# A change to a kernel

A Trainium2 kernel in Tile. Each change is traced through the code before it is run; then its result is given, and at the end why.

## The inputs

From the reference program:

~~~python
kernel_name = 'mk_xattn_ffn_d1_seqx_r4_3b9cda'
~~~

The reference program's inputs, by name, type and shape:

~~~text
x: float32 [8, 256, 512]
ctx_2048: float32 [8, 256, 512]
mask_Bx1x2048_fk1: float32 [8, 1, 512]
L0_xattn_Wq: float32 [256, 256]
L0_xattn_bq: float32 [256]
L0_xattn_Wk: float32 [256, 256]
L0_xattn_bk: float32 [256]
L0_xattn_Wv: float32 [256, 256]
L0_xattn_bv: float32 [256]
L0_ffn_router_w: float32 [8, 512]
L0_ffn_shared_gate: float32 [352, 512]
L0_ffn_shared_up: float32 [352, 512]
L0_ffn_shared_down: float32 [512, 352]
L0_ffn_w_gate: float32 [8, 352, 512]
L0_ffn_w_up: float32 [8, 352, 512]
L0_ffn_w_down: float32 [8, 512, 352]
~~~

## The kernel

This version passes the check below. Parts that the changes do not touch are left out, as marked.

~~~python
from collections import deque
from contextlib import ExitStack
# ... lines 3 to 12 stand in the diff
PSUM = bass.MemoryType.PSUM
P = 128
B, C, T = 8, 256, 512
HEADS, HD = 16, 16
E, I = 8, 352
NKC = T // P
ICH = [(0, 128), (128, 128), (256, 96)]
BIG = 1.0e6
# ... lines 21 to 26 stand in the diff
    tc: tile.TileContext,
    x: bass.AP,
    src: bass.AP,
    mask: bass.AP,
    Wq: bass.AP,
    bq: bass.AP,
    Wk: bass.AP,
    bk: bass.AP,
    Wv: bass.AP,
    bv: bass.AP,
    router_w: bass.AP,
    shared_gate: bass.AP,
    shared_up: bass.AP,
    shared_down: bass.AP,
    w_gate: bass.AP,
    w_up: bass.AP,
    w_down: bass.AP,
    out: bass.AP,
):
    nc = tc.nc
    ctx.enter_context(tc.manual_schedule())
    def pool(name, bufs, **kw):
        return ctx.enter_context(tc.tile_pool(name=name, bufs=bufs, **kw))
    const = pool("const", 1)
    wts = pool("wts", 1)
    one = pool("one", 1)
# ... lines 53 to 59 stand in the diff
    turn = [0]
    def evacuate(dst, ps):
        turn[0] ^= 1
        if turn[0]:
            nc.vector.tensor_copy(dst, ps)
        else:
            nc.scalar.copy(dst, ps)
    S = {}
    def load_batch(b, queues=None):
        q1, q2 = queues or (nc.sync, nc.sync)
        xt = two.tile([P, 2, T], F32, tag="x", name=f"x{b}")
        q1.dma_start(out=xt, in_=x[b].rearrange("(h p) t -> p h t", p=P))
        mb = one.tile([P, T], F32, tag="mb", name=f"mb{b}")
        q2.dma_start(out=mb, in_=mask[b, 0].partition_broadcast(P))
        ct = one.tile([P, 2, T], F32, tag="ctx", name=f"ctx{b}")
# ... lines 75 to 81 stand in the diff
    load_batch(0, (nc.sync, nc.scalar))
    wk_nat, wv_nat = load_square(Wk), load_square(Wv)
    ident = const.tile([P, P], F32, name="ident")
# ... lines 85 to 91 stand in the diff
        for a in range(2):
            row = NG * side + 2 * a
            nc.scalar.dma_start(out=bnat[row : row + 2, :, a, :], in_=by_group[a])
    alpha = const.tile([P, 2, 2, NG // 2], F32, name="alpha")
    beta = const.tile([P, 2, 2], F32, name="beta")
    mine = const.tile([P, 2], F32, name="mine")
    pt = ps_m.tile([P, 2, 2, NG // 2], F32, tag="mm", name="pt")
    nc.tensor.transpose(
        pt.rearrange("p s a c -> p (s a c)"), bnat.rearrange("r j a d -> r (j a d)"), ident[: 2 * NG, : 2 * NG]
    )
    nc.vector.tensor_scalar(alpha[:, 0], pt[:, 0], 0.25, None, ALU.mult)
    nc.vector.tensor_copy(alpha[:, 1], pt[:, 1])
    for a in range(2):
        r = HD * (1 - a)
        R0, R1, R2 = (rowis[:, r + i : r + i + 1] for i in range(3))
        nc.vector.tensor_reduce(mine[:, a : a + 1], rowis[:, HD * a : HD * a + HD], AX.X, ALU.add)
        nc.vector.tensor_scalar(beta[:, 0, a : a + 1], R0, -BIG, None, ALU.mult)
        nc.vector.tensor_add(beta[:, 1, a : a + 1], R0, R1)
        for R, big in ((R1, -BIG), (R0, BIG)):
            nc.vector.scalar_tensor_tensor(
                alpha[:, 0, a], R.to_broadcast([P, 2]), big, alpha[:, 0, a], ALU.mult, ALU.add
            )
        nc.vector.tensor_sub(alpha[:, 1, a], alpha[:, 1, a], R1.to_broadcast([P, 2]))
        nc.vector.tensor_add(beta[:, 1, a : a + 1], beta[:, 1, a : a + 1], R2)
    mhalf = const.tile([P, 1], F32, name="mhalf")
    nc.gpsimd.memset(mhalf, -0.5)
# ... lines 118 to 129 stand in the diff
    def turn_square(nat):
        pt = ps_m.tile([P, 2, 2, P], F32, tag="mm", name="pt")
        for kc in range(2):
            for oh in range(2):
                nc.tensor.transpose(pt[:, kc, oh, :], nat[:, oh, kc * P : (kc + 1) * P], ident)
        return pt.rearrange("p k o c -> p k (o c)")
    guT = wts.tile([P, E, 2, NKC, I], BF16, name="guT")
    dT = wts.tile([P, E, 3, T], BF16, name="dT")
# ... lines 138 to 144 stand in the diff
            nc.tensor.transpose(pt[:, kc, :], nat[:, kc * P : (kc + 1) * P], ident[:E, :E])
        nc.vector.tensor_copy(sguT[:, 1, :, I:], pt)
# ... lines 147 to 153 stand in the diff
                for kc in range(NKC):
                    nc.tensor.transpose(pt[:, kc, :n], nat[:n, kc * P : (kc + 1) * P], ident[:n, :n])
# ... lines 156 to 162 stand in the diff
                for ic, (i0, n) in enumerate(ICH):
                    nc.tensor.transpose(pt[:n, ic, :], nat[:, i0 : i0 + n], ident)
                cols = slice(hc * P, (hc + 1) * P)
                evacuate(dst[:, 0:2, cols], pt[:, 0:2, :])
                evacuate(dst[: ICH[2][1], 2, cols], pt[: ICH[2][1], 2, :])
            return go
        def of(gate, up, down, gu, d):
            for m, W in ((0, gate), (1, up)):
                for ic in range(3):
                    yield lambda W=W, m=m, ic=ic: up_rows(W, gu[:, m], ic)
            for hc in range(NKC):
                yield lambda hc=hc: down_rows(down, d, hc)
        todo = []
        for ex in [None] + list(range(E)):
            if ex is None:
                todo += of(shared_gate, shared_up, shared_down, sguT, sdT)
            else:
                todo += of(w_gate[ex], w_up[ex], w_down[ex], guT[:, ex], dT[:, ex])
        ahead = deque()
        def one_more():
            while todo and len(ahead) < 3:
                ahead.append(todo.pop(0)())
            ahead.popleft()()
        return [(0.5, one_more)] * len(todo)
    def norm_stats(row):
        mv = four.tile([P, 2], F32, tag="mv", name="mv")
        st = two.tile([P, 6], F32, tag="st", name="st")
        nc.vector.bn_stats(st, row)
        nc.vector.bn_aggr(mv, st)
        ve = two.tile([P, 1], F32, tag="ve", name="ve")
        nc.vector.tensor_scalar(ve, mv[:, 1:2], EPS, None, ALU.add)
# ... lines 194 to 196 left out
    def mask_context(b):
        s = S[b]
        for i in range(2):
            nc.gpsimd.tensor_mul(s["ctx"][:, i, :], s["ctx"][:, i, :], s["mb"])
    def start_stats(b, i):
        s = S[b]
        s["stats", i] = norm_stats(s["x"][:, i, :])
    def start_norm(b, engine):
        s = S[b]
        s["xm"] = xm = one.tile([P, 2, T], F32, tag="xm", name=f"xm{b}")
        for i in range(2):
            mv, rs = s["stats", i]
            nc.vector.tensor_scalar(xm[:, i, :], s["x"][:, i, :], mv[:, 0:1], rs, ALU.subtract, ALU.mult)
        for i in range(2):
            engine.tensor_mul(xm[:, i, :], xm[:, i, :], s["mb"])
    def project_v(b, only=None):
        if only in (None, 0):
            V = two.tile([P, 4, HEADS // 2, 3, HD], F32, tag="V", name=f"V{b}")
            nc.gpsimd.memset(V[:, :, :, 1, :].rearrange("p s h d -> p (s h) d"), 1.0)
            S[b]["V"] = V
        V = S[b]["V"]
        ct = S[b]["ctx"]
        by_pair = lambda t: t.rearrange("p (h o d) -> p o h d", o=2, d=HD)
        for sc in range(4) if only is None else [only]:
            ps = ps_m.tile([P, C], F32, tag="mm", name="psv")
            for kc in range(2):
                nc.tensor.matmul(
                    ps, ct[:, kc, sc * P : (sc + 1) * P], WvT[:, kc, :], start=(kc == 0), stop=(kc == 1)
                )
            for odd in range(2):
                nc.vector.scalar_tensor_tensor(
                    V[:, sc, :, 2 * odd, :],
                    by_pair(bvb)[:, odd], mcol[:, b * 4 + sc : b * 4 + sc + 1], by_pair(ps)[:, odd],
                    ALU.mult, ALU.add,
# ... lines 231 to 241 stand in the diff
                )
                EXTRA[G + a, side] = t
    def project_qk(G, side):
        b, g = divmod(G, NG)
        W, rhs = ((WqT, S[b]["xm"]), (WkT, S[b]["ctx"]))[side]
        ps = ps_m.tile([P, T], F32, tag="mm", name="psk" if side else "psq")
        for kc in range(2):
            nc.tensor.matmul(
                ps, W[:, kc, g // 2].rearrange("p j a d -> p (j a d)"), rhs[:, kc, :],
                start=(kc == 0), stop=(kc == 1),
            )
        for a in range(2):
            t = four.tile([P, T], F32, tag="qk"[side], name=f"{'qk'[side]}{G + a}")
            nc.vector.scalar_tensor_tensor(
                t, ps, mine[:, a : a + 1], EXTRA.pop((G + a, side)), ALU.mult, ALU.add
            )
            QK.setdefault(G + a, []).append(t)
    def row_max(G, tci, half, tag="s1"):
        q, k = QK[G]
        ps = ps_s.tile([P, 2, T], F32, tag=tag, name=tag)
        for jj in range(2):
            r = slice(32 * (2 * half + jj), 32 * (2 * half + jj) + 32)
            nc.tensor.matmul(ps[:, jj, :], q[r, tci * P : (tci + 1) * P], k[r, :], start=True, stop=True)
        c0 = 64 * half + HD * (1 - G % 2) + 2
        nc.vector.reduce_max(NM[G % 2][:, tci, c0 : c0 + 33 : 32], ps, axis=AX.X)
    def take_max(G):
        q, _ = QK[G]
        ps = ps_m.tile([P, T], F32, tag="mm", name="psn")
        for tci in range(NSTEP):
            nc.tensor.transpose(ps[:, tci * P : (tci + 1) * P], NM[G % 2][:, tci, :], ident)
        nc.vector.tensor_sub(q, q, ps)
    ET = {}
    def exp_scores(G, sc, half):
        q, k = QK[G]
        if (G, sc) not in ET:
            ET[G, sc] = {}
        ps = ps_s.tile([P, 2, T], F32, tag="s2", name="s2")
        for jj in range(2):
            r = slice(32 * (2 * half + jj), 32 * (2 * half + jj) + 32)
            nc.tensor.matmul(ps[:, jj, :], k[r, sc * P : (sc + 1) * P], q[r, :], start=True, stop=True)
        e = three.tile([P, 2, T], F32, tag="e", name="e")
        nc.scalar.activation(e, ps, AF.Exp)
        ET[G, sc][half] = e
    AVT = {}
    def attend(G, sc):
        b, g = divmod(G, NG)
        V = S[b]["V"]
        if sc == 0:
            AVT[G] = ps_av.tile([P, T], F32, tag="av", name="av")
        et = ET.pop((G, sc))
# ... lines 292 to 300 left out
    def divide_copy(G):
        u = one.tile([P, T], F32, tag="u", name=f"u{G}")
        nc.scalar.copy(u, AVT.pop(G))
        UT[G] = u
    OT = {}
    def divide(G):
        b, g = divmod(G, NG)
        u = UT.pop(G)
        ps = ps_m.tile([P, NSTEP, P], F32, tag="mm", name="psd")
        for tci in range(NSTEP):
            nc.tensor.transpose(ps[:, tci, :], u[:, tci * P : (tci + 1) * P], ident)
        if g % 2 == 0:
            OT[b, g // 2] = one.tile([P, NSTEP, 2, 4, HD], F32, tag="O", name=f"O{G}")
        blocks = ps.rearrange("p c (h k d) -> p (c h) k d", k=4, d=HD)
        rd = two.tile([P, 2 * NSTEP, 2, 1], F32, tag="rd16", name="rd")
        nc.vector.reciprocal(rd[:, :, :, 0], blocks[:, :, 1:3, 0])
        m = mcol[:, 4 * b : 4 * b + 4].rearrange("p (c o) -> p c o", o=1)
        by_c = rd.rearrange("p (c h) o x -> p c (h o x)", h=2)
        nc.vector.tensor_mul(by_c, by_c, m.to_broadcast([P, NSTEP, 4]))
        for o in range(2):
            nc.vector.tensor_mul(
                OT[b, g // 2][:, :, g % 2, o::2, :],
                ps.rearrange("p c (h k d) -> p c h k d", k=4, d=HD)[:, :, :, 3 * o, :],
                rd.rearrange("p (c h) o x -> p c h o x", h=2)[:, :, :, o, :].to_broadcast([P, NSTEP, 2, HD]),
            )
    def residual(b, tt):
        s = S[b]
        ps = ps_m.tile([P, T], F32, tag="mm", name="psx")
# ... lines 329 to 335 stand in the diff
        S[b]["tstats", tt] = norm_stats(S[b]["acc", tt])
    def token_norm(b, tt):
        s = S[b]
        acc = s["acc", tt]
        mv, rs = s.pop(("tstats", tt))
        xn = one.tile([P, T], F32, tag="rd", name="xn")
# ... lines 342 to 361 stand in the diff
        def logits():
            ps = ps_m.tile([P, 2, E], F32, tag="mm", name="psr")
            for tt in range(2):
                nc.tensor.transpose(ps[:, tt, :], S[b]["logT"][:, tt * P : (tt + 1) * P], ident[:E, :E])
            t["w"] = sm("w")
            nc.vector.tensor_copy(t["w"], ps)
        def shift():
            w, m = t["w"], sm("m", 1)
            nc.vector.reduce_max(m[:, :, 0], w, axis=AX.X)
            nc.vector.tensor_sub(w, w, wide(m))
            nc.scalar.activation(w, w, AF.Exp)
        def weights():
            w, m = t["w"], sm("m", 1)
            nc.vector.reduce_sum(m[:, :, 0], w, axis=AX.X)
            nc.vector.reciprocal(m, m)
            nc.vector.tensor_mul(w, w, wide(m))
# ... lines 378 to 384 stand in the diff
        def first(i):
            first, hit = sm("first", 1), t[i]
            nc.vector.reduce_max(first[:, :, 0], hit, axis=AX.X)
            nc.vector.tensor_tensor(hit, hit, wide(first), ALU.is_equal)
            if i == 0:
                t["left"] = sm("left")
# ... lines 391 to 405 stand in the diff
        def product(ps, m, ic, more=0):
            i0, n = ICH[ic]
            n += more
            xT = get()
            for kc in range(NKC):
                nc.tensor.matmul(
                    ps, gu[:, m, kc, i0 : i0 + n], xT[:, kc, :], start=(kc == 0), stop=(kc == NKC - 1)
                )
        def whole(m):
            t[m] = ps_m.tile([P, 2, C], F32, tag="mm", name="pg" if m == 0 else "pu")
        def gate():
            th = two.tile([P, 2, C], F32, tag="th", name="th")
# ... lines 418 to 424 stand in the diff
            if m == 0:
                t["gu"] = ps_m.tile([P, 2, C], F32, tag="mm", name="pgu")
            product(t["gu"][:n, m, :], m, 2) if e is not None or m == 0 else product(t["gu"][: n + E, m, :], m, 2, E)
        def last():
            th = two.tile([P, C], F32, tag="th", name="th")
            nc.scalar.activation(th[:n, :], t["gu"][:n, 0, :], AF.Tanh, scale=0.5)
            nc.vector.scalar_tensor_tensor(hs[e][:n, 2, :], th[:n, :], 1.0, t["gu"][:n, 1, :], ALU.add, ALU.mult)
            if e is None:
                S[b]["logT"] = logT = one.tile([E, C], F32, tag="logT", name="logT")
                nc.scalar.copy(logT, t["gu"][n : n + E, 1, :])
        def part(m, ic, *more):
            def go():
                if ic == 0:
                    whole(m)
                product(t[m][:, ic, :], m, ic)
# ... lines 440 to 448 stand in the diff
        ps = ps_m.tile([P, T], F32, tag="mm", name="psy")
        for ic, (i0, n) in enumerate(ICH):
            nc.tensor.matmul(
                ps, h[:n, ic, tt * P : (tt + 1) * P], d[:n, ic, :], start=(ic == 0), stop=(ic == 2)
            )
        acc = s["acc", tt]
        scale = 0.5 if e is None else s["comb"][:, tt, e : e + 1]
        nc.vector.scalar_tensor_tensor(acc, ps, scale, acc, ALU.mult, ALU.add)
    def ffn_units(b):
        hs = {}
        def gu_of(e):
            if e is None:
                return gate_up(lambda: S[b]["xT"], sguT, F32, "s", hs, e, b)
            return gate_up(lambda: S[b]["xTb"], guT[:, e], BF16, "", hs, e, b)
        def down_of(e):
            d = sdT if e is None else dT[:, e]
            cost = 2.6 if e is None else 0.66
# ... lines 466 to 501 stand in the diff
            for a in range(2):
                by_row = pt[:, kc, :].rearrange("p (c a j d) -> p c a j d", c=2, a=2, j=4)[:, :, a]
                at = dst[:, kc, :, :, a, :]
                if scale == 1.0:
                    nc.scalar.copy(at, by_row)
                else:
                    nc.scalar.mul(at, by_row, scale)
# ... lines 509 to 515 stand in the diff
    nc.tensor.transpose(pt, mnat, ident[: B * 4, : B * 4])
# ... lines 517 to 522 stand in the diff
        if r % 2 == 1 and r < 8:
            project_v(0, r // 2)
        if r == 7:
            take_max(0)
        if r == 0:
# ... lines 528 to 588 stand in the diff
                    mask_context(b + 1)
                if g == 1 and h in (2, 3) and b + 1 < B:
                    start_stats(b + 1, h - 2)
                if g == 1 and h == 5 and b + 1 < B:
# ... lines 593 to 616 stand in the diff
    "L0_ffn_router_w", "L0_ffn_shared_gate", "L0_ffn_shared_up", "L0_ffn_shared_down",
    "L0_ffn_w_gate", "L0_ffn_w_up", "L0_ffn_w_down",
]
_OUTS = [((B, C, T), "float32")]
def kernel(**inputs):
    import numpy as _np
    import concourse.bacc as _bacc
    import concourse.tile as _tile
    from concourse import mybir as _mybir
    from concourse.bass_utils import run_bass_kernel_spmd as _run
    nc = _bacc.Bacc("TRN2", target_bir_lowering=False, num_devices=1)
    arrays, args = {}, []
    for name in _INS:
        a = _np.ascontiguousarray(inputs[name])
        arrays[f"in_{name}_dram"] = a
        args.append(nc.dram_tensor(f"in_{name}_dram", a.shape, _mybir.dt.from_np(a.dtype), kind="ExternalInput").ap())
    for i, (shape, dtype) in enumerate(_OUTS):
        dt = _mybir.dt.from_np(_np.dtype(dtype))
        args.append(nc.dram_tensor(f"out_{i}_dram", shape, dt, kind="ExternalOutput").ap())
# ... lines 636 to 640 left out
~~~

## The check

Each version is built for the chip and then run in the instruction-level simulator with its race detector on. The run must end, and the outputs must be finite and agree with the reference within bounds. A version can fail by a data race, a semaphore race, a deadlock, NaN or inf, wrong values, a read of memory that it has not written, or a refusal by the build. The simulator fills memory that was never written with NaN and refuses most reads of bytes that still belong to an earlier tile. Tile gives a tile its slot at its first write; tiles of one tag take their slots in the order in which the code first writes them, while other ready work may be reordered; a deadlock over slots is found when the kernel is built.

## Change 1, to the kernel above

~~~diff
--- before.py
+++ after.py
@@ -3,10 +3,11 @@
 import concourse.bass as bass
 import concourse.tile as tile
 from concourse import mybir
-from concourse.masks import make_identity
+from concourse.masks import make_identity, make_upper_triangular
 from concourse._compat import with_exitstack
 F32 = mybir.dt.float32
 BF16 = mybir.dt.bfloat16
+I32 = mybir.dt.int32
 AF = mybir.ActivationFunctionType
 ALU = mybir.AluOpType
 AX = mybir.AxisListType
@@ -21,6 +22,9 @@
 EPS = 1e-5
 NG = 4
 NSTEP = 4
+NB = B - 1
+ROWS = 2 * NB * P
+NT = 2 * 2 * NB + E - 1
 @with_exitstack
 def xattn_ffn_kernel(
     ctx: ExitStack,
@@ -53,7 +57,8 @@
     two = pool("two", 2)
     three = pool("three", 3)
     four = pool("four", 4)
-    seven = pool("seven", 7)
+    six = pool("six", 6)
+    dram = pool("dram", 1, space=bass.MemoryType.DRAM)
     ps_s = pool("ps_s", 1, space=PSUM)
     ps_av = pool("ps_av", 1, space=PSUM)
     ps_m = pool("ps_m", 3, space=PSUM)
@@ -75,7 +80,7 @@
         q1.dma_start(out=ct, in_=src[b].rearrange("(h p) t -> p h t", p=P))
         S[b] = {"x": xt, "mb": mb, "ctx": ct}
     def load_square(W):
-        nat = seven.tile([P, 2, C], F32, tag="acc", name="wnat")
+        nat = six.tile([P, 2, C], F32, tag="acc", name="wnat")
         nc.scalar.dma_start(out=nat, in_=W.rearrange("(o p) c -> p o c", p=P))
         return nat
     wq_nat = load_square(Wq)
@@ -85,7 +90,7 @@
     make_identity(nc, ident)
     rowis = const.tile([P, 32], F32, name="rowis")
     nc.vector.tensor_reduce(rowis, ident.rearrange("p (j r) -> p r j", j=4), AX.X, ALU.add)
-    bnat = seven.tile([2 * NG, 4, 2, HD], F32, tag="acc", name="bnat")
+    bnat = six.tile([2 * NG, 4, 2, HD], F32, tag="acc", name="bnat")
     nc.vector.memset(bnat, 0.0)
     for side, bias in enumerate((bq, bk)):
         by_group = bias.rearrange("(c a j d) -> a c j d", a=2, j=4, d=HD)
@@ -118,12 +123,37 @@
     rank = const.tile([P, E], F32, name="rank")
     for e in range(E):
         nc.gpsimd.memset(rank[:, e : e + 1], float(E - e))
+    identb = const.tile([P, P], BF16, name="identb")
+    nc.gpsimd.tensor_copy(identb, ident)
+    before = const.tile([P, P], BF16, name="before")
+    make_upper_triangular(nc, before, 1.0, diag=False)
+    onesb = const.tile([P, P], BF16, name="onesb")
+    nc.gpsimd.memset(onesb, 1.0)
+    base0 = const.tile([P, E], F32, name="base0")
+    upto = const.tile([P, E, E], F32, name="upto")
+    nc.gpsimd.memset(upto, 0.0)
+    for e in range(E):
+        nc.gpsimd.memset(base0[:, e : e + 1], float(ROWS * e))
+        nc.gpsimd.memset(upto[:, e, : e + 1], 1.0)
+    tv = const.tile([P, NT], F32, name="tv")
+    nc.gpsimd.iota(tv, [[1, NT]], channel_multiplier=0, allow_small_or_imprecise_dtypes=True)
+    HIT = const.tile([P, NB, 2, 2, E], F32, name="HIT")
+    POS = const.tile([P, NB, 2, 2], F32, name="POS")
+    WT = const.tile([P, NB, 2, 2], F32, name="WT")
+    HZ = []
+    for i in range(2):
+        hz = const.tile([P, 3 * P], BF16, name=f"hz{i}")
+        nc.gpsimd.memset(hz[:, I:], 0.0)
+        HZ.append(hz)
     bvb = const.tile([P, C], F32, name="bvb")
     NM = []
     for i in range(2):
         nm = const.tile([P, NSTEP, P], F32, name=f"nm{i}")
         nc.gpsimd.memset(nm, 0.0)
         NM.append(nm)
+    xs = dram.tile([E * ROWS, T], BF16, name="xs")
+    ys = dram.tile([NT * P, T], F32, name="ys")
+    ACC = [[dram.tile([P, T], F32, name=f"accd{b}_{tt}") for tt in range(2)] for b in range(NB)]
     WqT = wts.tile([P, 2, 2, 4, 2, HD], F32, name="WqT")
     WkT = wts.tile([P, 2, 2, 4, 2, HD], F32, name="WkT")
     WvT = wts.tile([P, 2, C], F32, name="WvT")
@@ -138,7 +168,7 @@
     sguT = wts.tile([P, 2, NKC, I + E], F32, name="sguT")
     sdT = wts.tile([P, 3, T], F32, name="sdT")
     def load_router():
-        nat = seven.tile([E, T], F32, tag="acc", name="wnat")
+        nat = six.tile([E, T], F32, tag="acc", name="wnat")
         nc.sync.dma_start(out=nat, in_=router_w)
         pt = ps_m.tile([P, NKC, E], F32, tag="mm", name="pt")
         for kc in range(NKC):
@@ -147,7 +177,7 @@
     def weight_thunks():
         def up_rows(W, dst, ic):
             i0, n = ICH[ic]
-            nat = seven.tile([P, T], F32, tag="acc", name="wnat")
+            nat = six.tile([P, T], F32, tag="acc", name="wnat")
             nc.sync.dma_start(out=nat[:n, :], in_=W[i0 : i0 + n, :])
             def go():
                 pt = ps_m.tile([P, NKC, P], F32, tag="mm", name="pt")
@@ -156,7 +186,7 @@
                 evacuate(dst[:, :, i0 : i0 + n], pt[:, :, :n])
             return go
         def down_rows(W, dst, hc):
-            nat = seven.tile([P, I], F32, tag="acc", name="wnat")
+            nat = six.tile([P, I], F32, tag="acc", name="wnat")
             nc.sync.dma_start(out=nat, in_=W[hc * P : (hc + 1) * P, :])
             def go():
                 pt = ps_m.tile([P, 3, P], F32, tag="mm", name="pt")
@@ -231,11 +261,11 @@
                 )
     QK = {}
     EXTRA = {}
-    def extra_rows(G, engine):
+    def extra_rows(G, side, engine):
         b, g = divmod(G, NG)
-        for side in range(2):
+        if True:
             for a in range(2):
-                t = two.tile([P, T], F32, tag=f"extra{side}", name=f"extra{side}_{G + a}")
+                t = three.tile([P, T], F32, tag="extra", name=f"extra{side}_{G + a}")
                 engine.tensor_scalar(
                     t, S[b]["mb"], alpha[:, side, a, g // 2 : g // 2 + 1], beta[:, side, a : a + 1],
                     ALU.mult, ALU.add,
@@ -329,7 +359,7 @@
         O = OT.pop((b, tt)).rearrange("p c g j d -> p c (g j d)")
         for tci in range(NSTEP):
             nc.tensor.transpose(ps[:, tci * P : (tci + 1) * P], O[:, tci, :], ident)
-        acc = seven.tile([P, T], F32, tag="acc", name=f"acc{b}_{tt}")
+        acc = six.tile([P, T], F32, tag="acc", name=f"acc{b}_{tt}")
         nc.vector.tensor_add(acc, s["x"][:, tt, :], ps)
         s["acc", tt] = acc
     def token_stats(b, tt):
@@ -342,20 +372,30 @@
         nc.vector.tensor_scalar(xn, acc, mv[:, 0:1], rs, ALU.subtract, ALU.mult)
         nc.gpsimd.tensor_add(acc, acc, xn)
         s["xn", tt] = xn
+    LATE = {}
+    def late(tag):
+        if tag not in LATE:
+            LATE[tag] = one.tile([P, 4, T], BF16, tag=tag, name="late_" + tag)
+        return LATE[tag]
     def turn_tokens(b, tt):
         s = S[b]
         xn = s.pop(("xn", tt))
         if tt == 0:
-            s["xT"] = two.tile([P, NKC, C], F32, tag="xT", name=f"xT{b}")
-            s["xTb"] = two.tile([P, NKC, C], BF16, tag="xTb", name=f"xTb{b}")
+            s["xT"] = one.tile([P, NKC, C], F32, tag="xT", name=f"xT{b}")
+            if b >= NB:
+                s["xTb"] = late("xm")[:, 0:2, :].rearrange("p a (k c) -> p (a k) c", c=C)
         ps = ps_m.tile([P, NKC, P], F32, tag="mm", name="pst")
         for kc in range(NKC):
             nc.tensor.transpose(ps[:, kc, :], xn[:, kc * P : (kc + 1) * P], ident)
         cols = slice(tt * P, (tt + 1) * P)
         nc.scalar.copy(s["xT"][:, :, cols], ps)
-        nc.gpsimd.tensor_copy(s["xTb"][:, :, cols], s["xT"][:, :, cols])
+        if b >= NB:
+            nc.gpsimd.tensor_copy(s["xTb"][:, :, cols], s["xT"][:, :, cols])
+        else:
+            s["xnb", tt] = two.tile([P, T], BF16, tag="xnb", name="xnb")
+            nc.gpsimd.tensor_copy(s["xnb", tt], xn)
     def route(b):
-        sm = lambda nm, n=E: two.tile([P, 2, n], F32, tag="r_" + nm, name=nm)
+        sm = lambda nm, n=E: one.tile([P, 2, n], F32, tag="r_" + nm, name=nm)
         wide = lambda t: t.to_broadcast([P, 2, E])
         rank2 = rank.rearrange("p (o e) -> p o e", o=1).to_broadcast([P, 2, E])
         t = {}
@@ -378,7 +418,7 @@
         def pick(i):
             left = t["w"] if i == 0 else t["left"]
             best = sm("best", 1)
-            t[i] = hit = sm(f"hit{i}")
+            t[i] = hit = HIT[:, b, i] if b < NB else sm(f"hit{i}")
             nc.vector.reduce_max(best[:, :, 0], left, axis=AX.X)
             nc.vector.tensor_tensor(hit, left, wide(best), ALU.is_equal)
             nc.vector.tensor_mul(hit, hit, rank2)
@@ -391,15 +431,205 @@
                 nc.vector.scalar_tensor_tensor(t["left"], hit, -2.0, t["w"], ALU.mult, ALU.add)
         def combine():
             nc.vector.tensor_add(t[0], t[0], t[1])
-            comb16 = two.tile([P, 2, E], BF16, tag="r_comb16", name="comb16")
+            comb16 = one.tile([P, 2, E], BF16, tag="r_comb16", name="comb16")
             nc.vector.tensor_mul(comb16, t["w"], t[0])
             comb = sm("comb")
             nc.vector.tensor_scalar(comb, comb16, 0.5, None, ALU.mult)
             S[b]["comb"] = comb
+        def of_choice(x):
+            return x.rearrange("p (o t) e -> p o t e", o=1).to_broadcast([P, 2, 2, E])
+        def share():
+            w16 = one.tile([P, 2, E], BF16, tag="r_comb16", name="comb16")
+            nc.vector.tensor_copy(w16, t["w"])
+            part = one.tile([P, 2, 2, E], F32, tag="r_part", name="part")
+            nc.vector.scalar_tensor_tensor(part, HIT[:, b], 0.5, of_choice(w16), ALU.mult, ALU.mult)
+            nc.vector.reduce_sum(WT[:, b], part, axis=AX.X)
+            t["h16"] = h16 = one.tile([P, 2, E], BF16, tag="r_h16", name="h16")
+            nc.vector.tensor_add(h16, t[0], t[1])
+        def count():
+            h16 = t["h16"]
+            ps = ps_m.tile([P, 3, E], F32, tag="mm", name="psc")
+            nc.tensor.matmul(ps[:, 0], before, h16[:, 0], start=True, stop=True)
+            nc.tensor.matmul(ps[:, 1], before, h16[:, 1], start=True, stop=False)
+            nc.tensor.matmul(ps[:, 1], onesb, h16[:, 0], start=False, stop=True)
+            nc.tensor.matmul(ps[:, 2], onesb, h16[:, 0], start=True, stop=False)
+            nc.tensor.matmul(ps[:, 2], onesb, h16[:, 1], start=False, stop=True)
+            start = NEXT[0]
+            t["row"] = row = sm("row")
+            nc.vector.tensor_tensor(
+                row, ps[:, 0:2], start.rearrange("p (o e) -> p o e", o=1).to_broadcast([P, 2, E]), ALU.add
+            )
+            NEXT[0] = two.tile([P, E], F32, tag="r_next", name="next")
+            nc.vector.tensor_add(NEXT[0], start, ps[:, 2])
+        def place():
+            part = one.tile([P, 2, 2, E], F32, tag="r_part", name="part")
+            nc.vector.tensor_mul(part, HIT[:, b], of_choice(t["row"]))
+            nc.vector.reduce_sum(POS[:, b], part, axis=AX.X)
+            at = two.tile([P, 2, 2], I32, tag="r_at", name="at")
+            nc.vector.tensor_copy(at, POS[:, b])
+            for tt in range(2):
+                for i in range(2):
+                    nc.gpsimd.indirect_dma_start(
+                        xs[:, :], bass.IndirectOffsetOnAxis(ap=at[:, i, tt : tt + 1], axis=0),
+                        S[b]["xnb", tt][:, :], None,
+                    )
         return [
             (0.15, logits), (0.0, shift), (0.0, weights), (0.0, lambda: pick(0)), (0.0, lambda: first(0)),
-            (0.0, lambda: pick(1)), (0.0, lambda: first(1)), (0.0, combine),
-        ]
+            (0.0, lambda: pick(1)), (0.0, lambda: first(1)),
+        ] + ([(0.0, share), (0.4, count), (0.0, place)] if b < NB else [(0.0, combine)])
+    NEXT = [base0]
+    M = {}
+    def expert_map():
+        sm = lambda nm, n: one.tile([P] + n, F32, tag="m_" + nm, name=nm)
+        t = {}
+        row8 = lambda x: x.rearrange("p (o e) -> p o e", o=1)
+        col = lambda x: x.rearrange("p (n o) -> p n o", o=1)
+        def tiles():
+            n = t["n"] = sm("n", [E])
+            nc.vector.tensor_sub(n, NEXT[0], base0)
+            full = sm("wide", [E, 2 * NB])
+            thr = row8(tv[:, : 2 * NB]).to_broadcast([P, E, 2 * NB])
+            nc.vector.tensor_scalar(n, n, 1.0 / P, None, ALU.mult)
+            nc.vector.tensor_tensor(full, col(n).to_broadcast([P, E, 2 * NB]), thr, ALU.is_gt)
+            nc.vector.reduce_sum(n, full, axis=AX.X)
+        def ends():
+            part = sm("part", [E, E])
+            nc.vector.tensor_mul(part, upto, row8(t["n"]).to_broadcast([P, E, E]))
+            t["end"] = end = sm("end", [E])
+            nc.vector.reduce_sum(end, part, axis=AX.X)
+            t["shift"] = shift = sm("shift", [E])
+            nc.vector.tensor_sub(shift, end, t["n"])
+            nc.vector.scalar_tensor_tensor(shift, shift, float(P), base0, ALU.mult, ALU.subtract)
+        def experts():
+            t["past"] = past = sm("wide", [NT, E - 1])
+            nc.vector.tensor_tensor(
+                past, row8(t["end"][:, : E - 1]).to_broadcast([P, NT, E - 1]),
+                col(tv).to_broadcast([P, NT, E - 1]), ALU.is_le,
+            )
+            e = sm("e", [NT])
+            nc.vector.reduce_sum(e, past, axis=AX.X)
+            M["e"] = ei = one.tile([P, NT], I32, tag="m_ei", name="ei")
+            nc.vector.tensor_copy(ei, e)
+        def rows():
+            step = sm("step", [E - 1])
+            nc.vector.tensor_sub(step, t["shift"][:, 1:], t["shift"][:, : E - 1])
+            past = t["past"]
+            nc.vector.tensor_mul(past, past, row8(step).to_broadcast([P, NT, E - 1]))
+            r = sm("r", [NT])
+            nc.vector.reduce_sum(r, past, axis=AX.X)
+            nc.vector.scalar_tensor_tensor(r, tv, float(P), r, ALU.mult, ALU.subtract)
+            M["row"] = ri = one.tile([P, NT], I32, tag="m_ri", name="ri")
+            nc.vector.tensor_scalar(ri, r, float((E * ROWS) - P), None, ALU.min)
+        def back():
+            flat = "p b i t -> p (b i t)"
+            part = sm("wide", [4 * NB, E])
+            nc.vector.tensor_mul(
+                part, HIT.rearrange("p b i t e -> p (b i t) e"), row8(t["shift"]).to_broadcast([P, 4 * NB, E])
+            )
+            y = sm("y", [4 * NB])
+            nc.vector.reduce_sum(y, part, axis=AX.X)
+            M["y"] = yi = one.tile([P, NB, 2, 2], I32, tag="m_yi", name="yi")
+            nc.vector.tensor_add(yi.rearrange(flat), y, POS.rearrange(flat))
+        return [(0.0, f) for f in (tiles, ends, experts, rows, back)]
+    def expert_tiles():
+        X, XT, HT, TH, PY = {}, {}, {}, {}, {}
+        PIECE = 12
+        def ahead(t):
+            if t >= NT:
+                return
+            if t % PIECE == 0:
+                n = min(PIECE, NT - t)
+                _, rows = nc.values_load_multi_w_load_instructions(
+                    M["row"][0:1, t : t + n], engines=(mybir.EngineType.SP,), min_val=0, max_val=E * ROWS - P
+                )
+                M["rows"] = {**M.get("rows", {}), **{t + i: r for i, r in enumerate(rows)}}
+            X[t] = late("ctx")[:, t % 4, :]
+            nc.sync.dma_start(out=X[t], in_=xs[bass.ds(M["rows"].pop(t), P), :])
+        def turn(t):
+            if t == 0:
+                ahead(0), ahead(1)
+            ahead(t + 2)
+            if t % PIECE == 0:
+                n = min(PIECE, NT - t)
+                _, es = nc.values_load_multi_w_load_instructions(
+                    M["e"][0:1, t : t + n], engines=(mybir.EngineType.PE,), min_val=0, max_val=E - 1
+                )
+                M["es"] = {**M.get("es", {}), **{t + i: e for i, e in enumerate(es)}}
+            xg = X.pop(t)
+            ps = ps_m.tile([P, NKC, P], BF16, tag="mm", name="pxt")
+            for kc in range(NKC):
+                nc.tensor.transpose(ps[:, kc, :], xg[:, kc * P : (kc + 1) * P], identb)
+            XT[t] = late("xm")[:, 2 + t % 2, :].rearrange("p (k n) -> p k n", n=P)
+            nc.vector.tensor_copy(XT[t], ps)
+        def gate_up_of(t):
+            e = M["es"][t]
+            xT = XT.pop(t)
+            pg = ps_m.tile([P, I], F32, tag="mm", name="eg")
+            pu = ps_m.tile([P, I], F32, tag="mm", name="eu")
+            for kc in range(NKC):
+                for m, ps in ((0, pg), (1, pu)):
+                    nc.tensor.matmul(
+                        ps, xT[:, kc, :], guT[:, bass.ds(e, 1), m, kc, :].rearrange("p o i -> p (o i)"),
+                        start=(kc == 0), stop=(kc == NKC - 1),
+                    )
+            th = two.tile([P, I], F32, tag="th", name="eth")
+            nc.scalar.activation(th, pg, AF.Tanh, scale=0.5)
+            nc.vector.scalar_tensor_tensor(HZ[t % 2][:, :I], th, 1.0, pu, ALU.add, ALU.mult)
+        def turn_h(t):
+            ps = ps_m.tile([P, 3, P], BF16, tag="mm", name="pht")
+            for ic in range(3):
+                nc.tensor.transpose(ps[:, ic, :], HZ[t % 2][:, ic * P : (ic + 1) * P], identb)
+            HT[t] = two.tile([P, 3, P], BF16, tag="hT", name="hT")
+            nc.scalar.copy(HT[t], ps)
+        def down_of(t):
+            e = M["es"].pop(t)
+            ht = HT.pop(t)
+            ps = ps_m.tile([P, T], F32, tag="mm", name="ey")
+            for ic, (i0, n) in enumerate(ICH):
+                nc.tensor.matmul(
+                    ps, ht[:n, ic, :], dT[:n, bass.ds(e, 1), ic, :].rearrange("p o t -> p (o t)"),
+                    start=(ic == 0), stop=(ic == 2),
+                )
+            y = six.tile([P, T], F32, tag="acc", name="ey")
+            nc.scalar.copy(y, ps)
+            nc.sync.dma_start(out=ys[t * P : (t + 1) * P, :], in_=y)
+        todo = []
+        for t in range(NT + 2):
+            if t == 0:
+                todo.append((0.3, lambda: turn(0)))
+            if t < NT:
+                todo.append((1.3, lambda t=t: gate_up_of(t)))
+            if 1 <= t <= NT:
+                todo.append((0.2, lambda t=t: turn_h(t - 1)))
+            if t + 1 < NT:
+                todo.append((0.3, lambda t=t: turn(t + 1)))
+            if 1 <= t <= NT:
+                todo.append((0.7, lambda t=t: down_of(t - 1)))
+        return todo
+    def gather_back():
+        def fetch(b, tt):
+            a = six.tile([P, T], F32, tag="acc", name="back")
+            nc.sync.dma_start(out=a, in_=ACC[b][tt])
+            both = two.tile([P, 2, T], F32, tag="x", name="yg")
+            S[b]["back", tt] = a, both[:, 0, :], both[:, 1, :]
+            for g, i in ((both[:, 0, :], 0), (both[:, 1, :], 1)):
+                nc.gpsimd.indirect_dma_start(
+                    g, None, ys[:, :], bass.IndirectOffsetOnAxis(ap=M["y"][:, b, i, tt : tt + 1], axis=0)
+                )
+        def add(b, tt):
+            a, *gs = S[b].pop(("back", tt))
+            for i, g in enumerate(gs):
+                nc.vector.scalar_tensor_tensor(a, g, WT[:, b, i, tt : tt + 1], a, ALU.mult, ALU.add)
+            nc.sync.dma_start(out=out[b, tt * P : (tt + 1) * P, :], in_=a)
+        tiles = [(b, tt) for b in range(NB) for tt in range(2)]
+        todo = [lambda: fetch(*tiles[0])]
+        for this, nxt in zip(tiles, tiles[1:] + [None]):
+            def go(this=this, nxt=nxt):
+                if nxt:
+                    fetch(*nxt)
+                add(*this)
+            todo.append(go)
+        return [(0.0, f) for f in todo]
     def gate_up(get, gu, dt, tag, hs, e, b):
         t = {}
         unit = 0.44 if dt == BF16 else 1.72
@@ -418,7 +648,6 @@
             nc.scalar.activation(th, t[0], AF.Tanh, scale=0.5)
             t["th"] = th
         def first():
-            hs[e] = two.tile([P, 3, C], dt, tag="h" + tag, name="h", bufs=1 if dt == F32 else 2)
             nc.vector.scalar_tensor_tensor(hs[e][:, 0:2, :], t["th"], 1.0, t[1], ALU.add, ALU.mult)
         n = ICH[2][1]
         def rest(m):
@@ -440,9 +669,12 @@
                 for f in more:
                     f()
             return unit, go
+        def begin():
+            hs[e] = two.tile([P, 3, C], dt, tag="h" + tag, name="h", bufs=1 if dt == F32 else 2)
+            rest(0)
         return [
+            (unit, begin), (unit, lambda: (rest(1), last())),
             part(0, 0), part(0, 1, gate), part(1, 0), part(1, 1, first),
-            (unit, lambda: rest(0)), (unit, lambda: (rest(1), last())),
         ]
     def down(b, h, d, e, tt):
         s = S[b]
@@ -466,36 +698,49 @@
             return [(cost, lambda tt=tt: down(b, hs[e], d, e, tt)) for tt in range(2)]
         def store(tt):
             nc.sync.dma_start(out=out[b, tt * P : (tt + 1) * P, :], in_=S[b]["acc", tt])
+        def keep(tt):
+            nc.sync.dma_start(out=ACC[b][tt], in_=S[b]["acc", tt])
+        short = deque(route(b))
+        def mixed(parts):
+            todo = []
+            for i, part in enumerate(parts):
+                todo.append(part)
+                if i >= 1:
+                    for _ in range(2 if i >= 2 else 1):
+                        if short:
+                            todo.append(short.popleft())
+            return todo + list(short)
+        if b < NB:
+            d = down_of(None)
+            return mixed(gu_of(None) + [(d[tt][0], lambda tt=tt: (d[tt][1](), keep(tt))) for tt in range(2)])
         units = [None] + list(range(E))
-        some, short = gu_of(None) + down_of(None) + gu_of(0) + gu_of(1), route(b)
-        todo = []
-        for i, part in enumerate(some):
-            todo.append(part)
-            if 6 <= i < 6 + len(short):
-                todo.append(short[i - 6])
-        todo = [todo]
+        todo = mixed(gu_of(None) + down_of(None) + gu_of(0) + gu_of(1))
         for before, e in zip(units[1:], units[3:]):
-            todo.append(down_of(before) + gu_of(e))
-        todo.append(down_of(units[-2]))
+            todo += down_of(before) + gu_of(e)
+        todo += down_of(units[-2])
         last = down_of(units[-1])
-        todo[-1] += [
+        todo += [
             (last[tt][0], lambda tt=tt: (last[tt][1](), store(tt))) for tt in range(2)
         ]
         return todo
     last = B * NG
     LEAD = 2
-    queue = deque()
-    done = [0.0, 0.0]
-    def spend(us):
-        done[0] += us
-    def fill(until):
-        while queue and done[0] < until:
-            us, go = queue.popleft()
-            go()
-            done[0] += us
+    STEPS = 8 * NG
+    def fixed(g, h):
+        us = 1.3 + 0.45 + (1.8 if g % 2 == 0 and h in (2, 4) else 0) + (0.45 if g == 1 and h >= 4 else 0)
+        return us + (0.5 if h in (1, 6) or g % 2 == 0 and h in (4, 7) else 0)
+    def deal(plan, items, first, end):
+        room = [max(0.3, 3.5 - fixed(*divmod(n, 8))) for n in range(first, end)]
+        upto = [sum(room[: i + 1]) / sum(room) for i in range(len(room))]
+        total, us, n = sum(x for x, _ in items), 0.0, 0
+        for x, go in items:
+            us += x
+            while n + 1 < len(room) and us > upto[n] * total + 0.01:
+                n += 1
+            plan[first + n].append(go)
     for i in range(2):
         start_stats(0, i)
-    extra_rows(0, nc.vector)
+    extra_rows(0, 0, nc.vector)
     for nat, dst, scale in ((wq_nat, WqT, 0.25), (wk_nat, WkT, 1.0)):
         pt = turn_square(nat)
         for kc in range(2):
@@ -509,7 +754,7 @@
     nc.scalar.copy(WvT, turn_square(wv_nat))
     start_norm(0, nc.vector)
     mask_context(0)
-    mnat = seven.tile([B * 4, P], F32, tag="acc", name="mnat")
+    mnat = six.tile([B * 4, P], F32, tag="acc", name="mnat")
     nc.sync.dma_start(out=mnat, in_=mask.rearrange("b o (c p) -> (b o c) p", p=P))
     mcol = const.tile([P, B * 4], F32, name="mcol")
     pt = ps_m.tile([P, B * 4], F32, tag="mm", name="pt")
@@ -517,6 +762,7 @@
     nc.vector.tensor_copy(mcol, pt)
     nc.sync.dma_start(out=bvb, in_=bv.partition_broadcast(P))
     project_qk(0, 0)
+    extra_rows(0, 1, nc.vector)
     project_qk(0, 1)
     for r in range(8 + LEAD):
         row_max(r // 8, r % 8 // 2, r % 2, ("s1", "s2")[r % 2])
@@ -528,61 +774,49 @@
             load_router()
     weights = weight_thunks()
     PER = len(weights) // (E + 1)
-    EARLY = 5
-    FIXED = 8 * (1.0 + 0.45) + 0.5 + 1.8 + 0.5 + 0.45 + 0.5
+    TURNED = [(30, 0, 0)] + [(2, 0, 8)] * 5 + [(2, 0, 3), (5, 0, 0)]
+    KEPT = 3
+    behind = []
     for b in range(B):
-        if b == 0:
-            queue.extend(weights[: EARLY * PER])
-        else:
-            units = ffn_units(b - 1)
-            if b == 1:
-                for i in range(EARLY, E + 1):
-                    at = i - 4
-                    units[at] = units[at] + weights[i * PER : (i + 1) * PER]
-            for u in units:
-                queue.extend(u)
-        held = list(queue)
-        total = sum(us for us, _ in held) + NG * FIXED
-        if b > 0:
-            queue.clear()
-        done[0] = 0.0
+        plan = [[] for _ in range(STEPS)]
+        own = [[weights.pop(0) for _ in range(n)] for n in TURNED[b]]
+        deal(plan, own[0], 0, STEPS if b == 0 else 7)
+        if 0 < b < B - 1:
+            deal(plan, ffn_units(b - 1), 7, 22)
+            deal(plan, own[2], 23, STEPS)
+        elif b == B - 1:
+            deal(plan, ffn_units(b - 1), 7, 15)
+            deal(plan, expert_map(), 14, 17)
+            tiles = expert_tiles()
+            behind = tiles[-4 * KEPT :]
+            deal(plan, tiles[: -4 * KEPT], 17, STEPS)
         for g in range(NG):
             G = NG * b + g
             for h in range(8):
-                n = 8 * g + h
                 st, half = divmod(h, 2)
                 R = 8 * (G + 1) + h + LEAD
                 if R // 8 < last:
                     row_max(R // 8, (R % 8) // 2, R % 2)
                 exp_scores(G, st, 1 - half)
-                spend(1.0)
                 if h == 8 - LEAD and G + 1 < last:
                     take_max(G + 1)
-                    spend(0.5)
                 if half == 0 and st > 0:
                     attend(G, st - 1)
-                    spend(0.9)
                 if G > 0:
                     pb, pg = divmod(G - 1, NG)
                     if h == 0:
                         attend(G - 1, NSTEP - 1)
                         divide_copy(G - 1)
-                        spend(0.9)
                     elif h == 1:
                         divide(G - 1)
-                        spend(0.5)
                     elif h == 4 and pg % 2 == 1:
                         residual(pb, pg // 2)
-                        spend(0.5)
                     elif h == 5 and pg % 2 == 1:
                         token_stats(pb, pg // 2)
                     elif h == 6 and pg % 2 == 1:
                         token_norm(pb, pg // 2)
                     elif h == 7 and pg % 2 == 1:
                         turn_tokens(pb, pg // 2)
-                        spend(0.5)
-                        if pg == 3:
-                            queue.extend(held)
                 if g == 0 and h == 5 and b + 1 < B:
                     load_batch(b + 1)
                 if g == 1 and h == 0 and b + 1 < B:
@@ -593,24 +827,34 @@
                     start_norm(b + 1, nc.gpsimd)
                 if g == 1 and h >= 4 and b + 1 < B:
                     project_v(b + 1, h - 4)
-                    spend(0.45)
-                if g % 2 == 0 and h == 0 and G + 2 < last:
-                    extra_rows(G + 2, nc.gpsimd)
-                if g % 2 == 0 and h in (2, 3) and G + 2 < last:
-                    project_qk(G + 2, h - 2)
-                    spend(1.8)
-                fill(total * (n + 1) / (8 * NG))
-        fill(1e9)
+                if g % 2 == 0 and h in (0, 2) and G + 2 < last:
+                    extra_rows(G + 2, h // 2, nc.gpsimd)
+                if g % 2 == 0 and h in (2, 4) and G + 2 < last:
+                    project_qk(G + 2, h // 2 - 1)
+                for go in plan[8 * g + h]:
+                    go()
+    behind = deque(go for _, go in behind)
+    def some(n):
+        for _ in range(min(n, len(behind))):
+            behind.popleft()()
     attend(last - 1, NSTEP - 1)
     divide_copy(last - 1)
+    some(3)
     divide(last - 1)
+    some(3)
     residual(B - 1, 1)
     token_stats(B - 1, 1)
+    some(3)
     token_norm(B - 1, 1)
+    some(99)
     turn_tokens(B - 1, 1)
-    for u in ffn_units(B - 1):
-        for _, go in u:
-            go()
+    back = deque(gather_back())
+    for us, go in ffn_units(B - 1):
+        go()
+        if us > 0.3 and back:
+            back.popleft()[1]()
+    for _, go in back:
+        go()
 _INS = [
     "x", "ctx_2048", "mask_Bx1x2048_fk1",
     "L0_xattn_Wq", "L0_xattn_bq", "L0_xattn_Wk", "L0_xattn_bk", "L0_xattn_Wv", "L0_xattn_bv",
~~~

### Trace

1. The diff, in order.
 - Imports and constants: NB=7, ROWS=2·7·128=1792, NT=28+7=35.
 - Pools: tag "acc" goes from seven slots to six, and a DRAM pool is added.
 - Constants: identb, before, onesb, base0, upto, tv, HIT, POS, WT and two HZ. DRAM tiles: xs [14336,512], ys [4480,512] and 14 ACC.
 - `extra_rows` takes a side; tag "extra" has three slots.
 - `late` reuses tags "xm" and "ctx"; xT goes to one slot; xnb is new.
 - `route`'s existing tags go to one slot each, and it gains share, count and place.
 - New functions: expert_map, expert_tiles, gather_back.
 - `gate_up` runs chunk 2 first; in the main loop `queue`, `spend` and `fill` are replaced by `deal`.

2. Tile count. Seven batches of 256 tokens, two choices each, give 3584 rows. The sum of ceil(n_e/128) is at most (3584+8·127)/128 = 35.9, so 35 tiles suffice. One expert holds at most 1792 rows, which equals ROWS.

3. Positions. `before` is strictly upper, so out[m] sums p<m. Half 1 adds `onesb` times half 0. Are three groups in one bank safe? They run one after another, and only a finished group loses its has_written bits. By the Trainium skill's PSUM page `first_mm` clears bits, not data, so the sums stay. `ps[:, 2]` plus start is the next base. This closes.

4. Map. `end` is inclusive; `shift=(end-n)*128-base0`. Token row in ys = base0+rank+shift = first tile·128+rank, as wanted. In `rows`, the steps telescope from shift[0]=0, giving t·128−shift[e]. The used maximum is 7·1792+1664=14208, the bound of the load; unused tiles are clamped there. Expert index maximum is 7. In bounds.

5. Tag "acc", six slots. `one_more` holds at most three wnat at an allocation and leaves two. At step 20 of a middle batch acc(b-1,0), acc(b-1,1) and acc(b,0) may live, plus two wnat: five. From step 23, one acc plus three. In the tail two acc and two "back" tiles. This closes. Weight counts: 30+5·10+5+5=90=9·10; the last are turned by step 6 of batch 7, before expert tiles from step 17.

6. One-slot xT. xT(b) is first written at step 23 (g=2, h=7). Readers of xT(b-1) come from `deal(plan, ffn_units(b - 1), 7, 22)`, last step 21. xnb(b,0) is likewise written at 23, after `place` of batch b-1. Closed.

7. `late`. The last reads of xm7 and ctx7 are `project_qk(30, 0)` at step 2 and `project_qk(30, 1)` at step 4 of batch 7; late tiles start at 17. X uses slot t%4 with two ahead, so t+2 overwrites t-2, already turned. XT uses 2+t%2, with gate_up_of(t) issued before turn(t+1). xTb uses entries 0:2, disjoint. Next load_batch (h=5) follows the last ctx read (h=4) and the last mb read (h=2).

8. "extra", three slots. At h=0 side 0 writes two tiles. At h=2 `extra_rows(G + 2, h // 2, nc.gpsimd)` writes two more before `project_qk(G + 2, 0)` reads the first two: four tiles, three slots. Is it a deadlock? The fourth write sits on GpSimd and waits for the VectorE read of tile one. That read needs tile one, written earlier, a matmul on xm and WqT, and a "q" slot; none waits on a GpSimd instruction behind the fourth write. No cycle across queues. In the prologue, where both are on VectorE, the second call stands after `project_qk(0, 0)`, so no cycle there. It holds if the slot wait may be met by work printed later on another engine, which the stated rule on ready work allows.

9. PSUM "mm", three slots. gate_up now holds t["gu"] from `begin` to `last`, then t[0] to the tanh, then t[1]. `count` or logits adds one. gate_up_of takes pg and pu and finishes both in one item. Three are enough. `logits` is placed after i=1, where `last` has written logT.

10. One-slot route tags: m is reallocated after its last read; r_part in share and place is sequential; hit is persistent in HIT for b<7. `combine` lands by i=5, before the first routed down at batch 7. r_next with two slots holds start and next. `tiles` reads NEXT[0] at step 14, after the ffn items at 7-14. Closed.

11. Space, rough: xT −4 KiB, xTb −4, extra −2, acc −2 KiB. Added: HZ 1.5, xnb 2, hT 1.5, HIT 0.9, masks 1, map about 2.2 KiB plus small tiles. Net shrink.

12. Operands. Scatter and gather are on GpSimd, in DRAM and SBUF; offsets are [P,1] int32. Transposes write bf16 PSUM from bf16 input with even runs, which the Trainium skill's PSUM page allows. HZ columns 352:384 are zeroed before `turn_h` reads them. `place` and the xs loads share one Tile DRAM tile, so completion waits are generated; ys likewise, and all 4480 rows are written.

13. Padding rows. Does every loaded xs row have a writer? No: an expert's last tile reads up to 127 rows past its count, and spare tiles read wholly unwritten rows. Those may be NaN. Where does it go? xg has NaN in padding partitions. A transpose that moves data puts it in padding columns of XT only; the gate matmul makes padding token rows of pg; tanh, HZ and turn_h keep it per token; down_of writes padding rows of ys. gather_back names only rows shift+pos, never padding. NEXT, POS and WT do not depend on xs. So outputs stay finite if the transpose passes values through. The skill states that transposes write the input dtype uncast and never accumulate for 2-byte elements, which fits a move; it also describes a product with identity, under which NaN·0 would spread. This stays open, together with whether an intermediate NaN or an unwritten DRAM read is itself refused.

14. Tail. `yg` takes the "x" slots of batches 6 and 7; x7 is last read in `residual(B - 1, 1)`, before. fetch n+2 follows add n. `some(99)` drains the tiles before any gather. Closed.

15. Weighing. Indices, slots, order and space close. The riskiest access is the load of unwritten xs rows; the line that contains it is the gather by `M["y"]`, which never picks them, and the row-wise flow. Second is the fourth "extra" tile, whose wait is met from another queue. The forecast is a pass, with NaN on the way as the main alternative.

Verdict before the run: it passes the check (chance of passing: 60 in 100).

### Result

The version produced NaN or inf.

~~~text
NonfiniteError: xs_188 has 34816 nan elements, 53.125%
~~~

## Trying a fix

Step 13 found this: padding rows of `xs` have no writer, and the read itself may be refused. The message's 34816 elements are 68 rows of 512, 53.125% of one 128-row load. Every row that a load may reach needs a finite value before the scatters.

~~~diff
--- before.py
+++ after.py
@@ -775,4 +775,10 @@
     weights = weight_thunks()
     PER = len(weights) // (E + 1)
+    zeros = dT[:, 3:].rearrange("p e i t -> p (e i) t")[:, : ROWS // P, :]
+    nc.gpsimd.memset(zeros, 0.0)
+    for e in range(E):
+        nc.sync.dma_start(
+            out=xs[e * ROWS : (e + 1) * ROWS, :].rearrange("(p j) t -> p j t", j=ROWS // P), in_=zeros
+        )
     TURNED = [(30, 0, 0)] + [(2, 0, 8)] * 5 + [(2, 0, 3), (5, 0, 0)]
     KEPT = 3
~~~

Eight stores of 1792 rows fill all 14336 rows of `xs`, so partial and spare tiles load zeros where no token was scattered. The zeros borrow 14 of the 15 rows of `dT[:, 3:]`, whose weights are turned only in later batches, so no space is added. Tile orders stores before scatters and before the weight writes. Remaining risks are the rearranged views, the waits of the first scatter, and a fault further on in the expert tiles or the gather. Chance of passing: 80 in 100.

The patched version passed the check.

The run confirms that an unwritten part of `xs` was the fault and that no other fault hid behind it. It does not test a chip, where the patched version was not run. The patch cures: every row of `xs` is defined before any block load. It gives up some freedom: the eight stores go ahead of the weight loads on the sync queue, and the first weight writes into `dT[:, 3:]` wait for them.

## Why change 1 failed

The deciding rule is the check's own: memory that was never written is NaN, and NaN on the way fails the version, even if `M["y"]` never picks those rows. Before the change each routed expert read `s["xTb"]`, of which `turn_tokens` writes every column, and no packed buffer existed.

For the chip the failing version is unclear. DRAM would hold leftover bits, and `turn` transposes them against `identb`. The Trainium skill's pages describe the transpose both as `in.T @ identity` and as writing the input dtype uncast. If it multiplies, a NaN leftover reaches real tokens; if it only moves data, it stays in padding.

The trace in hindsight. Step 13 found the place, then followed the values only to the outputs and left open "whether an intermediate NaN or an unwritten DRAM read is itself refused". Step 15 turned that open point into a pass, with "the row-wise flow" as containment. The check lists "a read of memory that it has not written" among the failures, so the point was not open.

Counting would have settled it before the run: 35 tiles of 128 rows are 4480 row reads, against 3584 scattered rows, and nothing fills `xs`. Only an extreme routing, with every count a multiple of 128 and the spare tiles on written rows, would avoid an unwritten read. Step 13's containment was itself unproved, since it rested on a transpose that moves rather than multiplies.

The slot question of step 8 concerns lines that the patch leaves alone. The patched version has the same four writes to three slots and was built and run, so no deadlock lies there. The other recounted numbers, 90 weights and 14208 as the highest row, hold.

To carry over. When a scatter packs rows into a DRAM buffer and fixed-size blocks are read back, compare rows written with rows read, and find the line that fills the padding before the first block load; padding that is never selected still fails a check that fills unwritten memory with NaN.
